# Split of the softmax row scaling between the Vector and GpSimd engines in the attention steps, with a semaphore for each

A Trainium2 kernel in raw Bass, reviewed for correctness before it was run.

## The reference

~~~python
import numpy as np
import jax
import jax.numpy as jnp
def _softmax(x, axis=-1):
    return jax.nn.softmax(x, axis=axis)
def _gelu(x):
    return jax.nn.gelu(x, approximate=True)
def _silu(x):
    return jax.nn.silu(x)
def _sigmoid(x):
    return jax.nn.sigmoid(x)
def _layernorm(x, axis=-1, eps=1e-05):
    m = jnp.mean(x, axis=axis, keepdims=True)
    v = jnp.var(x, axis=axis, keepdims=True)
    return (x - m) / jnp.sqrt(v + eps)
def _scatter_add(tgt, idx, src, axis=0):
    return tgt.at[idx].add(src)
def _segment_sum(src, seg, n):
    return jax.ops.segment_sum(src, seg, n)
kernel_name = 'mk_seq_postln_d1_jaxref_r8_bc7341'
def setup_inputs(seed: int=0):
    np.random.seed(seed)
    _w = jnp.asarray
    def _L0_attn_setup():
        import math
        import jax, jax.numpy as jnp
        import numpy as np
        B, T, C, H, DQK, DV = (2, 256, 128, 16, 64, 64)
        key = jax.random.key(seed)
        ks = jax.random.split(key, 5)
        x = jax.random.normal(ks[0], (B, T, C), dtype=jnp.float32)
        w_q = jax.random.normal(ks[1], (H, DQK, C), dtype=jnp.float32) / math.sqrt(C)
        w_k = jax.random.normal(ks[2], (H, DQK, C), dtype=jnp.float32) / math.sqrt(C)
        w_v = jax.random.normal(ks[3], (H, DV, C), dtype=jnp.float32) / math.sqrt(C)
        w_o = jax.random.normal(ks[4], (DV * H, C), dtype=jnp.float32) / math.sqrt(C)
        return {'x': x, 'w_q': w_q, 'w_k': w_k, 'w_v': w_v, 'w_o': w_o}
    _L0_attn_in = _L0_attn_setup()
    def _L0_ffn_setup():
        import jax, jax.numpy as jnp
        import numpy as np
        H = 128
        I = 128
        E = 8
        key = jax.random.key(seed)
        ks = jax.random.split(key, 8)
        s = 0.02
        x = jax.random.normal(ks[0], (4, 256, H), dtype=jnp.float32)
        Wg = jax.random.normal(ks[1], (H, E), dtype=jnp.float32) * s
        bg = jnp.zeros((E,), dtype=jnp.float32)
        W1 = jax.random.normal(ks[2], (E, H, I), dtype=jnp.float32) * s
        b1 = jnp.zeros((E, I), dtype=jnp.float32)
        W2 = jax.random.normal(ks[3], (E, I, H), dtype=jnp.float32) * s
        b2 = jnp.zeros((E, H), dtype=jnp.float32)
        return {'x': x, 'Wg': Wg, 'bg': bg, 'W1': W1, 'b1': b1, 'W2': W2, 'b2': b2}
    _L0_ffn_in = _L0_ffn_setup()
    _d = {'L0_attn_x': _L0_attn_in['x'], 'L0_attn_w_q': _L0_attn_in['w_q'], 'L0_attn_w_k': _L0_attn_in['w_k'], 'L0_attn_w_v': _L0_attn_in['w_v'], 'L0_attn_w_o': _L0_attn_in['w_o'], 'L0_ffn_Wg': _L0_ffn_in['Wg'], 'L0_ffn_bg': _L0_ffn_in['bg'], 'L0_ffn_W1': _L0_ffn_in['W1'], 'L0_ffn_b1': _L0_ffn_in['b1'], 'L0_ffn_W2': _L0_ffn_in['W2'], 'L0_ffn_b2': _L0_ffn_in['b2']}
    _x0 = _d['L0_attn_x']
    _d['L0_attn_x'] = jax.random.normal(jax.random.fold_in(jax.random.key(seed), 1), (8, 512, 128), dtype=_x0.dtype)
    del _x0
    return _d
def reference(L0_attn_x, L0_attn_w_q, L0_attn_w_k, L0_attn_w_v, L0_attn_w_o, L0_ffn_Wg, L0_ffn_bg, L0_ffn_W1, L0_ffn_b1, L0_ffn_W2, L0_ffn_b2):
    def _L0_attn_ref(x, w_q, w_k, w_v, w_o):
        import math
        import jax, jax.numpy as jnp
        import numpy as np
        B, T, C, H, DQK, DV = (2, 256, 128, 16, 64, 64)
        n, t, c = x.shape
        q = jnp.einsum('ntc,hdc->nhtd', x, w_q)
        k = jnp.einsum('ntc,hdc->nhtd', x, w_k)
        v = jnp.einsum('ntc,hdc->nhtd', x, w_v)
        scale = 1.0 / math.sqrt(w_q.shape[1])
        a = jnp.einsum('nhtd,nhsd->nhts', q, k) * scale
        causal = jnp.arange(t)[:, None] < jnp.arange(t)[None, :]
        a = jnp.where(causal[None, None, :, :], -jnp.inf, a)
        a = jax.nn.softmax(a, axis=3)
        y = jnp.einsum('nhts,nhsd->nthd', a, v).reshape(n, t, -1)
        return y @ w_o
    def _L0_ffn_ref(x, Wg, bg, W1, b1, W2, b2):
        import jax, jax.numpy as jnp
        import numpy as np
        H = 128
        I = 128
        E = 8
        B, S, Hd = x.shape
        xf = x.reshape(-1, Hd)
        logits = xf @ Wg + bg
        gates = jax.nn.softmax(logits, axis=-1)
        idx = jnp.argmax(gates, axis=-1)
        h = jax.nn.gelu(jnp.einsum('th,ehi->tei', xf, W1) + b1, approximate=False)
        y = jnp.einsum('tei,eih->teh', h, W2) + b2
        out = jnp.take_along_axis(y, idx[:, None, None], axis=1)[:, 0, :]
        return out.reshape(B, S, Hd)
    x = L0_attn_x
    x = _layernorm(x + _L0_attn_ref(x, L0_attn_w_q, L0_attn_w_k, L0_attn_w_v, L0_attn_w_o), axis=-1)
    x = _layernorm(x + _L0_ffn_ref(x, L0_ffn_Wg, L0_ffn_bg, L0_ffn_W1, L0_ffn_b1, L0_ffn_W2, L0_ffn_b2), axis=-1)
    return x
_drawn_inputs = setup_inputs
def setup_inputs(seed=0):
    import zlib
    import numpy as np
    out = dict(_drawn_inputs(seed))
    spreads = {'L0_ffn_bg': (0.0, 0.1), 'L0_ffn_b1': (0.0, 0.701), 'L0_ffn_b2': (0.0, 0.1)}
    factors = {}
    for name, (base, spread) in spreads.items():
        noise = np.random.default_rng([zlib.crc32(name.encode()), seed]).standard_normal(out[name].shape)
        drawn = base * np.exp(spread * noise) if base else spread * noise
        out[name] = jnp.asarray(drawn.astype(out[name].dtype))
    for name, factor in factors.items():
        out[name] = (out[name] * factor).astype(out[name].dtype)
    return out
~~~

## The kernel before

This version passed the check below.

Parts that the change does not touch are left out, as marked.

~~~python
from contextlib import ExitStack
import concourse.bass as bass
from concourse import mybir
F32 = mybir.dt.float32
F32R = mybir.dt.float32r
BF16 = mybir.dt.bfloat16
ACT = mybir.ActivationFunctionType
ALU = mybir.AluOpType
AX = mybir.AxisListType
P = 128
MASKED = -1e30
LN_EPS = 1e-5
def layer(nc, x, xT, wq, wk, wv, wo, Wg, bg, W1, W2, b12, out):
    B, C, S = xT.shape
    PAIRS = wq.shape[0]
    E = Wg.shape[1]
    D = P // 2
    NT = S // P
    TILES = B * NT
    STEPS = B * PAIRS
    QSCALE = float(D) ** -0.5
    SUMMED = 3
    PICKED = E - SUMMED
    assert C == P and NT == 4
    with ExitStack() as ctx:
        def sb(name, shape, dt):
            return ctx.enter_context(nc.sbuf_tensor(name, shape, dt))
        def sem(name):
            return ctx.enter_context(nc.semaphore(name))
# ... lines 30 to 44 left out
        def sb1(name, shape, dt):
            return attn.enter_context(nc.sbuf_tensor(name, shape, dt))
# ... lines 47 to 62 left out
        sums = sb1("sums", [P, NT, 2], F32)
        rsums = sb1("rsums", [P, NT, 2], F32)
        z_hi = sb1("z_hi", [P, S], F32R)
        z_lo = sb1("z_lo", [P, S], F32R)
        yT_attn = sb1("yT_attn", [P, S], F32)
        with ExitStack() as setup:
            def sb0(name, shape, dt):
                return setup.enter_context(nc.sbuf_tensor(name, shape, dt))
# ... lines 71 to 74 left out
            xT_raw = sb0("xT_raw", [P, B, S], F32)
        probs = sb1("probs", [P, 2, 2, S], F32)
        pT23_hi = sb1("pT23_hi", [P, 4, 2, 2, P], F32R)
        pT23_lo = sb1("pT23_lo", [P, 4, 2, 2, P], F32R)
# ... lines 79 to 113 left out
        bank = [ctx.enter_context(nc.psum_tensor(f"bank{i}", [P, S], F32)) for i in range(8)]
# ... lines 115 to 134 left out
            return not isinstance(g, int) or 0 <= g < B
        def first(g):
            return isinstance(g, int) and g == 0
        flat = [t[:, :, :].rearrange("p e i -> p (e i)") for t in (w1_raw, w1_hi, w1_lo, w2_raw, w2_hi, w2_lo)]
        experts_weights = ((wg_raw[:, :], wg_halves[:, 0, :], wg_halves[:, 1, :]), tuple(flat[0:3]),
                           (b_raw[:, :], b_halves[:, 0, :], b_halves[:, 1, :]), tuple(flat[3:6]))
        def closes(p, b):
            return isinstance(p, int) and p == 0 and not first(b)
        def attention_steps(engine, step):
            def batch(b, b_next):
                step(b * PAIRS, 0, b, b)
                with engine.Fori(1, PAIRS - 1) as p:
                    step(b * PAIRS + p, p, b, b)
                step(b * PAIRS + PAIRS - 1, PAIRS - 1, b, b_next)
            batch(0, 1)
            with engine.Fori(1, B - 1) as b:
                batch(b, b + 1)
            batch(B - 1, B - 1)
        def transposed(use, half):
            pT23, pT01 = ((pT23_hi, pT01_hi), (pT23_lo, pT01_lo))[half]
            if use < 2:
                return pT23[:, 0:4, use, 1, :]
            if use < 4:
                return pT23[:, 0:3, use - 2, 0, :]
            return pT01[:, 0:2, 0:2, 1, :] if use == 4 else pT01[:, 0, 0:2, 0, :]
        def transposes_of(use):
            t = t_bank[use % 2]
            if use == 4:
                return t[:, :].rearrange("p (j h n) -> p j h n", j=2, h=2)
            blocks = (4, 4, 3, 3, None, 2)[use]
            return t[:, 0:blocks * P].rearrange("p (k n) -> p k n", n=P)
        def expert_slots(engine, slots):
            for g in range(-2, 2):
                slots(g, g % 2)
            with engine.Fori(1, B // 2 - 1) as half:
                for parity in range(2):
                    slots(half * 2 + parity, parity)
            for g in range(B - 2, B + 2):
                slots(g, g % 2)
        wqk_first_loaded = sem("wqk_first_loaded")
        wqk_rest_loaded = sem("wqk_rest_loaded")
        wvo_loaded = sem("wvo_loaded")
        xT_first_loaded = sem("xT_first_loaded")
        xT_rest_loaded = sem("xT_rest_loaded")
        xT_0_loaded = sem("xT_0_loaded")
        x_raw_loaded = sem("x_raw_loaded")
        x_rounded = sem("x_rounded")
        x_split = sem("x_split")
        x_moved = sem("x_moved")
        wqk_moved = sem("wqk_moved")
        wvo_moved = sem("wvo_moved")
        ident_rounded = sem("ident_rounded")
        scaled = sem("scaled")
        tr_rounded = sem("tr_rounded")
        tr_split = sem("tr_split")
        z_psum = sem("z_psum")
        z_rounded = sem("z_rounded")
        z_split = sem("z_split")
        z_used = sem("z_used")
        y_copied = sem("y_copied")
        r1_psum = sem("r1_psum")
        r1_kept = sem("r1_kept")
        pool_zero = sem("pool_zero")
        consts_ready = sem("consts_ready")
        xT_split = sem("xT_split")
        wqk_psum = sem("wqk_psum")
        wqk_rounded = sem("wqk_rounded")
        wqk_split = sem("wqk_split")
        wvo_split = sem("wvo_split")
        half_xT = sem("half_xT")
        g_psum = sem("g_psum")
        g_rounded = sem("g_rounded")
        wvo_psum = sem("wvo_psum")
        wvo_rounded = sem("wvo_rounded")
        g_split = sem("g_split")
        g_joined = sem("g_joined")
        scores_ready = sem("scores_ready")
        negmax_ready = sem("negmax_ready")
        probs_ready = sem("probs_ready")
        tr_psum = sem("tr_psum")
        rsums_ready = sem("rsums_ready")
        stats_ready = sem("stats_ready")
        aggr_ready = sem("aggr_ready")
        meanvar_ready = sem("meanvar_ready")
        w_loaded = sem("w_loaded")
        bg_loaded = sem("bg_loaded")
        b_loaded = sem("b_loaded")
        w_rounded = sem("w_rounded")
        w_split = sem("w_split")
        small_raw = sem("small_raw")
        small_rounded = sem("small_rounded")
        small_split = sem("small_split")
        var1_ready = sem("var1_ready")
        var2_ready = sem("var2_ready")
        pow2_ready = sem("pow2_ready")
        rstd1_ready = sem("rstd1_ready")
        x1_ready = sem("x1_ready")
        x1_kept = sem("x1_kept")
        x1T_psum = sem("x1T_psum")
        x1T_rounded = sem("x1T_rounded")
        x1T_split = sem("x1T_split")
        logits_psum = sem("logits_psum")
        logits_ready = sem("logits_ready")
        argmax_step = sem("argmax_step")
        chosen_ready = sem("chosen_ready")
# ... lines 240 to 330 left out
                store(g - 4)
            for g in range(B - 4, B):
                store(g)
            sp.wait_ge(stored, 16 * B)
        @block.gpsimd
        def _(pool):
            pool.memset(ident[:, :], 0.0).then_inc(pool_zero, 1)
            pool.memset(mask[:, :], 0.0).then_inc(pool_zero, 1)
            pool.memset(zeros[:, :], 0.0).then_inc(pool_zero, 1)
            pool.wait_ge(pool_zero, 3)
            pool.affine_select(out=ident[:, :], in_=ident[:, :], compare_op=ALU.not_equal, fill=1.0, base=0,
                               pattern=[[-1, P]], channel_multiplier=1).then_inc(consts_ready, 1)
            pool.affine_select(out=mask[:, S - P:S], in_=mask[:, S - P:S], compare_op=ALU.is_ge, fill=MASKED, base=0,
                               pattern=[[-1, P]], channel_multiplier=1).then_inc(consts_ready, 1)
            pool.wait_ge(consts_ready, 1)
            pool.tensor_tensor(ident_r[:, :], ident[:, :], zeros[:, 0:P], ALU.add).then_inc(ident_rounded, 1)
            def split_x(b):
                pool.wait_ge(x_raw_loaded, 16 * (b + 1))
                if not first(b):
                    pool.wait_ge(x_moved, 16 * b)
                pool.tensor_tensor(x_next[:, 0, :, :], x_raw[:, :, :], zeros_x, ALU.add).then_inc(x_rounded, 1)
                pool.wait_ge(x_rounded, b + 1)
                pool.tensor_tensor(x_next[:, 1, :, :], x_raw[:, :, :], x_next[:, 0, :, :].bitcast(F32), ALU.subtract
                                   ).then_inc(x_split, 1)
            zeros_x = zeros[:, 0:S].rearrange("p (t c) -> p t c", c=C)
            for b in range(B):
                pool.wait_ge(half_xT, b + 1)
                pool.tensor_tensor(xT_lo[:, b, :], xT_raw[:, b, :], xT_hi[:, b, :].bitcast(F32), ALU.subtract
                                   ).then_inc(xT_split, 1)
                if b == 0:
                    split_x(0)
            def join_g(n):
                pool.wait_ge(g_split, 2 * n + 2)
                pool.tensor_tensor(g_32[:, :, :], g_hi[:, :, :].bitcast(F32), g_lo[:, :, :].bitcast(F32), ALU.add
                                   ).then_inc(g_joined, 1)
            for e in range(E):
                pool.memset(rank[:, e:e + 1], float(E - e)).then_inc(small_raw, 1)
            pool.memset(pick_raw[:, :, :], 0.0).then_inc(small_raw, 1)
            pool.memset(eps[:, :], LN_EPS).then_inc(small_raw, 1)
            pool.memset(minus_half[:, :], -0.5).then_inc(small_raw, 1)
            pool.wait_ge(small_raw, E + 3)
            pool.affine_select(out=pick_raw[:, :, :], in_=pick_raw[:, :, :], compare_op=ALU.not_equal, fill=1.0,
                               base=0, pattern=[[-1, E], [0, P]], channel_multiplier=1).then_inc(small_raw, 1)
            pool.wait_ge(small_raw, E + 4)
            pool.tensor_tensor(pick[:, :, :].rearrange("k e p -> k (e p)"),
                               pick_raw[:, :, :].rearrange("k e p -> k (e p)"), zeros[0:E, :], ALU.add).then_inc(small_rounded, 1)
            join_g(0)
            def scale(g, turn, slot, i, heads):
                pool.wait_ge(rsums_ready, 6 * g + turn)
                for h in heads:
                    row = probs[:, slot, h, 0:(i + 1) * P]
                    pool.tensor_tensor(row, row, rsums[:, i, h:h + 1].broadcast_to([P, (i + 1) * P]), ALU.mult
                                       ).then_inc(scaled, 1)
            def step(g, p, b, b_next):
                scale(g, 1, 0, 3, (0,))
                scale(g, 2, 0, 3, (1,))
                scale(g, 3, 1, 2, (0,))
                scale(g, 4, 1, 2, (1,))
                scale(g, 5, 0, 1, (0, 1))
                scale(g, 6, 1, 0, (0, 1))
                if isinstance(p, int) and p == 0 and (not isinstance(b, int) or b < B - 1):
                    split_x(b + 1)
                join_g(g + 1)
            def first_rstd(tiles, batches):
                pool.wait_ge(meanvar_ready, batches)
                n = tiles.stop - tiles.start
                pool.tensor_tensor(rstd1[:, tiles], meanvar[:, tiles, 1], eps[:, 0:n], ALU.add).then_inc(var1_ready, 1)
                pool.wait_ge(var1_ready, 1)
                pool.tensor_tensor(rstd1[:, tiles], rstd1[:, tiles], minus_half[:, 0:n], ALU.pow
                                   ).then_inc(rstd1_ready, 1)
            attention_steps(pool, step)
            first_rstd(slice(0, TILES), B)
            for n, (raw, hi, lo) in enumerate(experts_weights):
                pool.wait_ge(w_rounded, n + 1)
                pool.tensor_tensor(lo, raw, hi.bitcast(F32), ALU.subtract).then_inc(w_split, 1)
            def products(src, dst, mask, done, spread_at=None):
                for e in range(SUMMED):
                    if spread_at is not None:
                        pool.wait_ge(spread_ready, spread_at + e + 1)
                    for half in range(2):
                        pool.tensor_tensor(dst[half][:, e, :], src[half], mask[:, e, :], ALU.mult).then_inc(done, 1)
            def slots(g, parity):
                if live(g - 2):
                    pool.wait_ge(r2_aggr, g - 1)
                    pool.tensor_tensor(rstd2[:, :], aggr[:, :, 1], eps[:, 0:NT], ALU.add).then_inc(var2_ready, 1)
                    pool.tensor_tensor(shift2[:, :], zeros[:, 0:NT], aggr[:, :, 0], ALU.subtract).then_inc(var2_ready, 1)
                    pool.wait_ge(var2_ready, 2 * (g - 1))
                    pool.tensor_tensor(rstd2[:, :], rstd2[:, :], minus_half[:, 0:NT], ALU.pow).then_inc(pow2_ready, 1)
                    pool.wait_ge(pow2_ready, g - 1)
                    pool.tensor_tensor(shift2[:, :], shift2[:, :], rstd2[:, :], ALU.mult).then_inc(rstd2_ready, 1)
                if live(g + 1):
                    pool.wait_ge(x1T_split, g + 2)
                    if not first(g + 1):
                        pool.wait_ge(h_psum, g + 1)
                    products((x1T_hi[:, 1 - parity, :].bitcast(F32), x1T_lo[:, 1 - parity, :].bitcast(F32)),
                             (m1_hi, m1_lo), spread[:, 1 - parity, :, :], m1_ready, (g + 1) * E)
                if live(g):
                    pool.wait_ge(h_split, g + 1)
                    if not first(g):
                        pool.wait_ge(yT_psum, g)
                    products((h_hi[:, parity, :].bitcast(F32), h_lo[:, parity, :].bitcast(F32)), (m2_hi, m2_lo),
                             spread[:, parity, :, :], m2_ready)
            expert_slots(pool, slots)
        @block.tensor
        def _(pe):
            def three(out_ap, a_hi, a_lo, b_hi, b_lo, **last):
                pe.matmul(out_ap, a_lo, b_hi, start=True, stop=False)
                pe.matmul(out_ap, a_hi, b_lo, start=False, stop=False)
                return pe.matmul(out_ap, a_hi, b_hi, start=False, stop=True)
            def batch_of(t, b, w=slice(0, S)):
                return t[:, bass.ds(b, 1), w].rearrange("p n s -> p (n s)")
            def project_g(n, b):
                pe.wait_ge(wqk_moved, 16 * (n + 1))
                for h in range(2):
                    three(s_bank[0][h][:, :], wqk_now[:, 0, h, :], wqk_now[:, 1, h, :], batch_of(xT_hi, b),
                          batch_of(xT_lo, b)).then_inc(g_psum, 1)
            def scores(slot, i, b, g=None):
                w = (i + 1) * P
                t = slice(i * P, w)
                parts = ((g_lo, xT_hi), (g_hi, xT_lo), (g_hi, xT_hi)) if i else ((g_32, xT_0),)
                for h in range(2):
                    if g is not None:
                        pe.wait_ge(g_split, 2 * g + h + 1)
                    for n, (a, c) in enumerate(parts):
                        last = pe.matmul(s_bank[slot][h][:, 0:w], a[:, h, t], batch_of(c, b, slice(0, w)),
                                         start=(n == 0), stop=(n == len(parts) - 1))
                    last.then_inc(scores_ready, 1)
            def transposes(use, slot, blocks):
                for n, (h, j) in enumerate(blocks):
                    last = pe.transpose(t_bank[use % 2][:, n * P:(n + 1) * P], probs[:, slot, h, j * P:(j + 1) * P],
                                        ident[:, :])
                last.then_inc(tr_psum, 1)
            def z_products(g, src, blocks):
                for j in range(blocks):
                    tiles = slice(1, 2) if j == blocks - 1 else slice(0, 2)
                    out_ap = z_bank[:, :].rearrange("c (h t n) -> c h t n", h=2, t=2)[:, :, tiles, :]
                    hi, lo = (t[:, j, :, tiles, :] for t in src)
                    pe.matmul(out_ap, x_now[:, 1, j, :], hi, start=(j == 0), stop=False)
                    pe.matmul(out_ap, x_now[:, 0, j, :], lo, start=False, stop=False)
                    last = pe.matmul(out_ap, x_now[:, 0, j, :], hi, start=False, stop=(j == blocks - 1))
                last.then_inc(z_psum, 1)
            def y_products(tiles, whole):
                out_ap = y_bank[:, tiles * P:(tiles + 2) * P]
                for h in range(2):
                    z = slice(h * 2 * P, (h + 1) * 2 * P)
                    pe.matmul(out_ap, wvo_now[:, 1, h, :], z_hi[:, z], start=False, stop=False)
                    pe.matmul(out_ap, wvo_now[:, 0, h, :], z_lo[:, z], start=False, stop=False)
                    last = pe.matmul(out_ap, wvo_now[:, 0, h, :], z_hi[:, z], start=False, stop=(whole and h == 1))
                last.then_inc(z_used, 1)
            def residual(b):
                pe.matmul(y_bank[:, :], ident_r[:, :], batch_of(xT_lo, b), start=True, stop=False)
                pe.matmul(y_bank[:, :], ident_r[:, :], batch_of(xT_hi, b), start=False, stop=False)
            def transpose_back(b):
                pe.wait_ge(y_copied, b + 1)
                for i in range(NT):
                    last = pe.transpose(t_bank[0][:, i * P:(i + 1) * P], yT_attn[:, i * P:(i + 1) * P], ident[:, :])
                last.then_inc(r1_psum, 1)
            def finish_23(g):
                pe.wait_ge(z_split, 2 * g - 1)
                pe.wait_ge(wvo_moved, 16 * g)
                y_products(2, False)
                pe.wait_ge(tr_split, 6 * g)
                z_products(g, (pT01_hi, pT01_lo), 2)
            def finish_01(g, whole):
                pe.wait_ge(z_split, 2 * g)
                y_products(0, whole)
            def step(g, p, b, b_next):
                scores(0, 3, b, g)
                if not first(g):
                    finish_23(g)
                scores(1, 2, b)
                pe.wait_ge(scaled, 8 * g + 1)
                if closes(p, b):
                    pe.wait_ge(r1_kept, b)
                elif not isinstance(p, int) or p:
                    pe.wait_ge(r1_kept, b + 1)
                transposes(0, 0, [(0, j) for j in range(4)])
                pe.wait_ge(scaled, 8 * g + 2)
                transposes(1, 0, [(1, j) for j in range(4)])
                scores(0, 1, b)
                pe.wait_ge(scaled, 8 * g + 3)
                pe.wait_ge(tr_split, 6 * g + 1)
                transposes(2, 1, [(0, j) for j in range(3)])
                pe.wait_ge(scaled, 8 * g + 4)
                pe.wait_ge(tr_split, 6 * g + 2)
                transposes(3, 1, [(1, j) for j in range(3)])
                pe.wait_ge(g_joined, g + 1)
                scores(1, 0, b)
                if not first(g):
                    finish_01(g, closes(p, b))
                pe.wait_ge(scaled, 8 * g + 6)
                pe.wait_ge(tr_split, 6 * g + 3)
                transposes(4, 0, [(h, j) for j in range(2) for h in range(2)])
                project_g(g + 1, b_next)
                pe.wait_ge(scaled, 8 * g + 8)
                pe.wait_ge(tr_split, 6 * g + 4)
                transposes(5, 1, [(0, 0), (1, 0)])
                if isinstance(p, int) and p == 0:
                    pe.wait_ge(x_moved, 16 * (b + 1))
                z_products(g, (pT23_hi, pT23_lo), 4)
                if closes(p, b):
                    pe.wait_ge(tr_split, 6 * g + 5)
                    transpose_back(b - 1)
                if isinstance(p, int) and p == 0:
                    residual(b)
            def weight_products(a, c, n, done):
                for h in range(2):
                    r = slice(h * D, (h + 1) * D)
                    for m in range(4):
                        last = pe.matmul(product_bank(done, n, h)[:, m * C:(m + 1) * C], a[r, n * 4 + m, :],
                                         c[r, n * 4 + m, :], start=True, stop=True)
                    last.then_inc(done, 1)
            pe.wait_ge(wqk_first_loaded, 32)
            weight_products(wq_sb, wk_sb, 0, wqk_psum)
            pe.wait_ge(wqk_rest_loaded, 32)
            weight_products(wq_sb, wk_sb, 1, wqk_psum)
            pe.wait_ge(wvo_loaded, 32)
            weight_products(wv_sb, wo_sb, 0, wvo_psum)
            pe.wait_ge(xT_split, 1)
            project_g(0, 0)
            pe.wait_ge(wqk_split, 2)
            weight_products(wv_sb, wo_sb, 1, wvo_psum)
            pe.wait_ge(consts_ready, 2)
            pe.wait_ge(ident_rounded, 1)
            pe.wait_ge(xT_0_loaded, 16)
            pe.wait_ge(xT_split, B)
            pe.wait_ge(wvo_split, 4)
            attention_steps(pe, step)
            finish_23(STEPS)
            finish_01(STEPS, True)
            transpose_back(B - 1)
            def slots(g, parity):
                def chosen_of(k):
                    return chosenT[:, bass.ds(k, 1), :].rearrange("e n s -> e (n s)")
                def expert(out_bank, w, e, m, **when):
                    (w_hi, w_lo), (m_hi, m_lo) = w, m
                    pe.matmul(out_bank[:, :], w_hi[:, e, :], m_lo, start=when["start"], stop=False)
                    pe.matmul(out_bank[:, :], w_lo[:, e, :], m_hi, start=False, stop=False)
                    return pe.matmul(out_bank[:, :], w_hi[:, e, :], m_hi, start=False, stop=when["stop"])
                def bias(half_of, k):
                    pe.matmul(sum_bank[:, :], b_halves[:, 1, half_of], chosen_of(k), start=False, stop=False)
                    return pe.matmul(sum_bank[:, :], b_halves[:, 0, half_of], chosen_of(k), start=False, stop=True)
                def first_layer(picks):
                    for n in picks:
                        if n >= 3:
                            pe.wait_ge(h_picked, g * PICKED + n - 2)
                        elif not first(g) and not first(g - 1) and n == 0:
# ... lines 578 to 646 left out
        def _(act):
            def round_g(n):
                for h in range(2):
                    act.wait_ge(g_psum, 2 * n + h + 1)
                    act.activation(g_hi[:, h, :], s_bank[0][h][:, :], ACT.Copy).then_inc(g_rounded, 1)
            def exps(g, n, slot, i, h):
                w = (i + 1) * P
                act.wait_ge(negmax_ready, 8 * g + n)
                act.activation(probs[:, slot, h, 0:w], s_bank[slot][h][:, 0:w], ACT.Exp, scale=-1.0,
                               bias=negmax[:, i, h:h + 1], accum_out=sums[:, i, h:h + 1]).then_inc(probs_ready, 1)
            def round_transposes(g, use):
# ... lines 658 to 665 left out
            def round_products(n, psum, hi, done):
                for h in range(2):
                    act.wait_ge(psum, 2 * n + h + 1)
                    act.activation(hi(n * 4, h), product_bank(psum, n, h)[:, :].rearrange("p (a c) -> p a c", c=C),
                                   ACT.Copy, scale=QSCALE if psum is wqk_psum else 1.0).then_inc(done, 1)
            act.wait_ge(xT_first_loaded, 16)
            act.activation(xT_hi[:, 0, :], xT_raw[:, 0, :], ACT.Copy).then_inc(half_xT, 1)
# ... lines 673 to 710 left out
            def slots(g, parity):
# ... lines 712 to 734 left out
                        act.activation(spread[:, 1 - parity, e, :], spread_bank[e % 2][:, :], ACT.Copy
                                       ).then_inc(spread_ready, 1)
                if live(g - 2):
                    act.wait_ge(rstd2_ready, g - 1)
                    if not first(g - 2):
                        act.wait_ge(stored, 16 * (g - 2))
                    for i in range(NT):
                        last = act.activation(out_sb[:, i, :], r2[:, i, :], ACT.Identity, bias=shift2[:, i:i + 1],
                                              scale=rstd2[:, i:i + 1])
                    last.then_inc(out_ready, 1)
            expert_slots(act, slots)
        @block.vector
        def _(dve):
            def split_g(n):
                for h in range(2):
                    dve.wait_ge(g_rounded, 2 * n + h + 1)
                    dve.tensor_tensor(g_lo[:, h, :], s_bank[0][h][:, :], g_hi[:, h, :].bitcast(F32), ALU.subtract
                                      ).then_inc(g_split, 1)
            def split_transposes(g, use):
                dve.wait_ge(tr_rounded, 6 * g + use + 1)
                dve.tensor_tensor(transposed(use, 1), transposes_of(use), transposed(use, 0).bitcast(F32), ALU.subtract
                                  ).then_inc(tr_split, 1)
            def split_z(n):
                dve.wait_ge(z_rounded, n)
                dve.tensor_tensor(z_lo[:, :], z_bank[:, :], z_hi[:, :].bitcast(F32), ALU.subtract).then_inc(z_split, 1)
            def wait_for(signal, count, cell):
                dve.wait_ge(signal, count)
                dve.memset(carrier[:, cell:cell + 1], 0.0)
            def split_products(n, psum, rounded, hi, lo, done):
                for h in range(2):
                    dve.wait_ge(rounded, 2 * n + h + 1)
                    dve.scalar_tensor_tensor(out=lo(n * 4, h),
                                             in0=product_bank(psum, n, h)[:, :].rearrange("p (a c) -> p a c", c=C),
                                             scalar=QSCALE if psum is wqk_psum else 1.0, in1=hi(n * 4, h).bitcast(F32),
                                             op0=ALU.mult, op1=ALU.subtract).then_inc(done, 1)
            split_products(0, wqk_psum, wqk_rounded, wqk_hi_of, wqk_lo_of, wqk_split)
            split_products(1, wqk_psum, wqk_rounded, wqk_hi_of, wqk_lo_of, wqk_split)
            split_products(0, wvo_psum, wvo_rounded, wvo_hi_of, wvo_lo_of, wvo_split)
            split_g(0)
            split_products(1, wvo_psum, wvo_rounded, wvo_hi_of, wvo_lo_of, wvo_split)
            dve.memset(carrier[:, 0:1], 0.0).then_inc(r1_kept, 1)
            def mask_scores(g, n, slot, i, heads=(0, 1)):
                w = (i + 1) * P
                for h in heads:
                    s = s_bank[slot][h][:, 0:w]
                    wait_for(scores_ready, 8 * g + 2 * n + h + 1, 5 + 2 * n + h)
                    dve.tensor_tensor_reduce(out=s, in0=s, in1=mask[:, S - w:S], scale=-1.0, scalar=-MASKED,
                                             op0=ALU.add, op1=ALU.min, accum_out=negmax[:, i, h:h + 1]
                                             ).then_inc(negmax_ready, 1)
            def invert_sums(g, probs_count, i, heads):
                dve.wait_ge(probs_ready, 8 * g + probs_count)
                dve.reciprocal(rsums[:, i, heads], sums[:, i, heads]).then_inc(rsums_ready, 1)
            def first_stats(b):
                wait_for(r1_psum, b + 1, 13)
                dve.tensor_copy(x_sb[:, bass.ds(b * NT, NT), :].rearrange("p t c -> p (t c)"), t_bank[0][:, :]
                                ).then_inc(r1_kept, 1)
                wait_for(r1_kept, b + 2, 0)
                for i in range(NT):
                    dve.bn_stats(stats[:, i, :], x_sb[:, b * NT + i, :]).then_inc(stats_ready, 1)
                wait_for(stats_ready, b * NT + NT, 1)
                for i in range(NT):
                    last = dve.bn_aggr(aggr[:, i, :], stats[:, i, :])
                last.then_inc(aggr_ready, 1)
                dve.wait_ge(aggr_ready, b + 1)
                dve.tensor_copy(meanvar[:, bass.ds(b * NT, NT), :], aggr[:, :, :]).then_inc(meanvar_ready, 1)
            def step(g, p, b, b_next):
                if not first(g):
                    split_z(2 * g - 1)
                mask_scores(g, 0, 0, 3)
                invert_sums(g, 1, 3, slice(0, 1))
                invert_sums(g, 2, 3, slice(1, 2))
                mask_scores(g, 1, 1, 2)
                if not first(g):
                    split_z(2 * g)
                invert_sums(g, 3, 2, slice(0, 1))
                split_transposes(g, 0)
                invert_sums(g, 4, 2, slice(1, 2))
                mask_scores(g, 2, 0, 1)
                split_transposes(g, 1)
                invert_sums(g, 6, 1, slice(0, 2))
                split_transposes(g, 2)
                split_transposes(g, 3)
                mask_scores(g, 3, 1, 0)
                invert_sums(g, 8, 0, slice(0, 2))
                split_transposes(g, 4)
                split_g(g + 1)
                split_transposes(g, 5)
                if closes(p, b):
                    first_stats(b - 1)
            attention_steps(dve, step)
            split_z(2 * STEPS - 1)
            split_z(2 * STEPS)
            first_stats(B - 1)
            def pick_outs(k, picks, dst, mask, outs, done):
                for n in picks:
                    e = SUMMED + n
                    if n == 0:
                        dve.wait_ge(outs, k * PICKED + 1)
                        dve.tensor_tensor(dst[:, :], pick_bank[0][:, :], mask[:, e, :], ALU.mult).then_inc(done, 1)
                    else:
                        wait_for(outs, k * PICKED + n + 1, 4 + n)
                        wait_for(done, k * PICKED + n, 8 + n)
                        dve.copy_predicated(dst[:, :], mask[:, e, :].bitcast(mybir.dt.uint16), pick_bank[n % 3][:, :]
                                            ).then_inc(done, 1)
            def add_summed(k, dst, psum, picked, done):
                dve.wait_ge(picked, (k + 1) * PICKED)
                dve.wait_ge(psum, k + 1)
                dve.tensor_tensor(dst[:, :], dst[:, :], sum_bank[:, :], ALU.add).then_inc(done, 1)
            def choose(k):
                dve.wait_ge(logits_psum, k + 1)
                dve.tensor_tensor(logits[:, :, :], logits_bank[:, 0:NT * E].rearrange("p (t e) -> p t e", e=E),
                                  bg_sb[:, :].unsqueeze(1).broadcast_to([P, NT, E]), ALU.add).then_inc(argmax_step, 1)
                dve.wait_ge(argmax_step, 5 * k + 1)
                dve.tensor_reduce(best[:, :], logits[:, :, :], AX.X, ALU.max).then_inc(argmax_step, 1)
                dve.wait_ge(argmax_step, 5 * k + 2)
                dve.tensor_tensor(ranked[:, :, :], logits[:, :, :], best[:, :].unsqueeze(2).broadcast_to([P, NT, E]),
                                  ALU.is_equal).then_inc(argmax_step, 1)
                dve.wait_ge(argmax_step, 5 * k + 3)
                dve.tensor_tensor(ranked[:, :, :], ranked[:, :, :], rank[:, :].unsqueeze(1).broadcast_to([P, NT, E]),
                                  ALU.mult).then_inc(argmax_step, 1)
                dve.wait_ge(argmax_step, 5 * k + 4)
                dve.tensor_reduce(best[:, :], ranked[:, :, :], AX.X, ALU.max).then_inc(argmax_step, 1)
                dve.wait_ge(argmax_step, 5 * k + 5)
                dve.tensor_tensor(chosen[:, :, :], ranked[:, :, :], best[:, :].unsqueeze(2).broadcast_to([P, NT, E]),
                                  ALU.is_equal).then_inc(chosen_ready, 1)
            def slots(g, parity):
                def pick_h(picks):
                    if live(g):
                        if picks[0] == 0:
                            dve.wait_ge(spread_ready, (g + 1) * E)
                            if not first(g):
                                dve.wait_ge(h_ready, g)
                        pick_outs(g, picks, h_pick, spread[:, parity, :, :], h_outs, h_picked)
                def pick_y(picks):
                    if live(g - 1):
                        if picks[0] == 0 and not first(g - 1):
                            dve.wait_ge(back_psum, g - 1)
# ... lines 872 to 903 left out
                if live(g + 2):
# ... lines 905 to 907 left out
                    for i in range(NT):
                        tile = (g + 2) * NT + i
                        last = dve.tensor_scalar(x1_now[:, i, :], x_sb[:, bass.ds(tile, 1), :].rearrange("p n c -> p (n c)"),
                                                 meanvar[:, bass.ds(tile, 1), 0], rstd1[:, bass.ds(tile, 1)],
                                                 ALU.subtract, ALU.mult)
                    last.then_inc(x1_ready, 1)
                if live(g):
# ... lines 915 to 929 left out
def kernel(**inputs):
# ... lines 931 to 936 left out
    B, S, C = x.shape
    H, D, _ = a["attn_w_q"].shape
    E = a["ffn_W1"].shape[0]
# ... lines 940 to 955 left out
    args = [nc.dram_tensor(k, v.shape, _mybir.dt.from_np(v.dtype), kind="ExternalInput").ap() for k, v in arrays.items()]
    out = nc.dram_tensor("out", (B * S, C), _mybir.dt.float32, kind="ExternalOutput").ap()
# ... lines 958 to 961 left out
~~~

## The change

The GpSimd engine scaled all eight probability rows of an attention step, and the TensorE transposes waited on it. The change moves the first row and the four short rows to the Vector engine, which already holds the reciprocals and can apply them with `tensor_scalar` and a per-partition scalar. GpSimd keeps the three long rows in the middle of the step. The single counter `scaled` becomes `scaled_dve` (five per step) and `scaled_pool` (three per step), so each wait is met by one engine's increments.

~~~diff
--- before.py
+++ after.py
@@ -183,9 +183,10 @@
         x_moved = sem("x_moved")
         wqk_moved = sem("wqk_moved")
         wvo_moved = sem("wvo_moved")
         ident_rounded = sem("ident_rounded")
-        scaled = sem("scaled")
+        scaled_dve = sem("scaled_dve")
+        scaled_pool = sem("scaled_pool")
         tr_rounded = sem("tr_rounded")
         tr_split = sem("tr_split")
         z_psum = sem("z_psum")
         z_rounded = sem("z_rounded")
@@ -379,16 +380,13 @@
                 pool.wait_ge(rsums_ready, 6 * g + turn)
                 for h in heads:
                     row = probs[:, slot, h, 0:(i + 1) * P]
                     pool.tensor_tensor(row, row, rsums[:, i, h:h + 1].broadcast_to([P, (i + 1) * P]), ALU.mult
-                                       ).then_inc(scaled, 1)
+                                       ).then_inc(scaled_pool, 1)
             def step(g, p, b, b_next):
-                scale(g, 1, 0, 3, (0,))
                 scale(g, 2, 0, 3, (1,))
                 scale(g, 3, 1, 2, (0,))
                 scale(g, 4, 1, 2, (1,))
-                scale(g, 5, 0, 1, (0, 1))
-                scale(g, 6, 1, 0, (0, 1))
                 if isinstance(p, int) and p == 0 and (not isinstance(b, int) or b < B - 1):
                     split_x(b + 1)
                 join_g(g + 1)
             def first_rstd(tiles, batches):
@@ -498,32 +496,32 @@
                 scores(0, 3, b, g)
                 if not first(g):
                     finish_23(g)
                 scores(1, 2, b)
-                pe.wait_ge(scaled, 8 * g + 1)
+                pe.wait_ge(scaled_dve, 5 * g + 1)
                 if closes(p, b):
                     pe.wait_ge(r1_kept, b)
                 elif not isinstance(p, int) or p:
                     pe.wait_ge(r1_kept, b + 1)
                 transposes(0, 0, [(0, j) for j in range(4)])
-                pe.wait_ge(scaled, 8 * g + 2)
+                pe.wait_ge(scaled_pool, 3 * g + 1)
                 transposes(1, 0, [(1, j) for j in range(4)])
                 scores(0, 1, b)
-                pe.wait_ge(scaled, 8 * g + 3)
+                pe.wait_ge(scaled_pool, 3 * g + 2)
                 pe.wait_ge(tr_split, 6 * g + 1)
                 transposes(2, 1, [(0, j) for j in range(3)])
-                pe.wait_ge(scaled, 8 * g + 4)
+                pe.wait_ge(scaled_pool, 3 * g + 3)
                 pe.wait_ge(tr_split, 6 * g + 2)
                 transposes(3, 1, [(1, j) for j in range(3)])
                 pe.wait_ge(g_joined, g + 1)
                 scores(1, 0, b)
                 if not first(g):
                     finish_01(g, closes(p, b))
-                pe.wait_ge(scaled, 8 * g + 6)
+                pe.wait_ge(scaled_dve, 5 * g + 3)
                 pe.wait_ge(tr_split, 6 * g + 3)
                 transposes(4, 0, [(h, j) for j in range(2) for h in range(2)])
                 project_g(g + 1, b_next)
-                pe.wait_ge(scaled, 8 * g + 8)
+                pe.wait_ge(scaled_dve, 5 * g + 5)
                 pe.wait_ge(tr_split, 6 * g + 4)
                 transposes(5, 1, [(0, 0), (1, 0)])
                 if isinstance(p, int) and p == 0:
                     pe.wait_ge(x_moved, 16 * (b + 1))
@@ -783,8 +781,13 @@
                                              ).then_inc(negmax_ready, 1)
             def invert_sums(g, probs_count, i, heads):
                 dve.wait_ge(probs_ready, 8 * g + probs_count)
                 dve.reciprocal(rsums[:, i, heads], sums[:, i, heads]).then_inc(rsums_ready, 1)
+            def scale(g, turn, slot, i, heads):
+                dve.wait_ge(rsums_ready, 6 * g + turn)
+                for h in heads:
+                    row = probs[:, slot, h, 0:(i + 1) * P]
+                    dve.tensor_scalar(row, row, rsums[:, i, h:h + 1], None, ALU.mult).then_inc(scaled_dve, 1)
             def first_stats(b):
                 wait_for(r1_psum, b + 1, 13)
                 dve.tensor_copy(x_sb[:, bass.ds(b * NT, NT), :].rearrange("p t c -> p (t c)"), t_bank[0][:, :]
                                 ).then_inc(r1_kept, 1)
@@ -801,8 +804,9 @@
                 if not first(g):
                     split_z(2 * g - 1)
                 mask_scores(g, 0, 0, 3)
                 invert_sums(g, 1, 3, slice(0, 1))
+                scale(g, 1, 0, 3, (0,))
                 invert_sums(g, 2, 3, slice(1, 2))
                 mask_scores(g, 1, 1, 2)
                 if not first(g):
                     split_z(2 * g)
@@ -811,12 +815,14 @@
                 invert_sums(g, 4, 2, slice(1, 2))
                 mask_scores(g, 2, 0, 1)
                 split_transposes(g, 1)
                 invert_sums(g, 6, 1, slice(0, 2))
+                scale(g, 5, 0, 1, (0, 1))
                 split_transposes(g, 2)
                 split_transposes(g, 3)
                 mask_scores(g, 3, 1, 0)
                 invert_sums(g, 8, 0, slice(0, 2))
+                scale(g, 6, 1, 0, (0, 1))
                 split_transposes(g, 4)
                 split_g(g + 1)
                 split_transposes(g, 5)
                 if closes(p, b):
~~~

## The check

The check is the build for the chip, then a run in the instruction-level simulator with its race detector on. The run must end, and the outputs must be finite and agree with the reference within bounds. The ways it can end:

A. it passes
B. a data race: two accesses to the same memory (SBUF, PSUM or DRAM) that nothing orders, a PSUM bank conflict among them
C. a semaphore race: a wait that different increments can meet, or an increment or clear that is not ordered with a wait and can change what the wait sees
D. deadlock or hang: instructions wait on each other for ever, whether the build finds the cycle, the simulator stops, or the run times out
E. NaN or inf turns up in an output or on the way
F. wrong values: finite, but they differ from the reference by more than the check allows
G. a read of memory that was never written or still holds another tile's data, or an access out of bounds
H. the build refuses the kernel: no space, an operand or instruction that the hardware rules do not allow, or a check of the builder such as low-precision accumulation
I. the chip stops the program with an error

## The review, before the run

**Counts.** On DVE, turn 1 gives one increment, turn 5 two and turn 6 two, so five per step. PE waits for `5 * g + 1`, `5 * g + 3` and `5 * g + 5`, before uses 0, 4 and 5. On Pool, turns 2, 3 and 4 give one each, and PE waits for `3 * g + 1`, `+ 2` and `+ 3` before uses 1, 2 and 3. Each wait covers the slot and heads that the transposes then read. At g = 63 the totals are 320 and 192. Each semaphore has one incrementing engine, so no wait can be met by a stray increment.

**DVE self-wait.** `dve.wait_ge(rsums_ready, 6 * g + turn)` follows the matching `invert_sums` in DVE program order: first, fifth and sixth of six per step. It can always be met. It also closes the same-engine read-after-write on the [P,1] scalar, a hazard the Trainium skill's "VectorE: DVE Perf Modes" page says program order does not cover.

**Deadlock.** The moved calls add no wait on another engine to DVE. Each `scaled_dve` value depends on the same `rsums_ready` count that Pool needed before. Pool loses three waits. `split_x(b + 1)` now runs after turn 4, but its waits are on x loads and moves. The move can at most need the previous batch's last `z_products`, issued in `finish_23` before the scores that feed turn 3. That adds no cycle.

**`probs`.** ACT writes a row. DVE has waited `probs_ready` 8g+1, 8g+6 or 8g+8 in `invert_sums` before scaling it. Pool gets the same order through `rsums_ready`. DVE and Pool work on disjoint rows.
- Slot 0 is rewritten only after `scores(0, 1, b)`, which PE issues after waiting for `scaled_dve` 5g+1 and `scaled_pool` 3g+1.
- Slot 1 is rewritten after `scores(1, 0, b)`, behind `scaled_pool` 3g+3.
- The next step's scores stand behind 5g+5.

**`rsums`.** Pool's reads of step g reach DVE's next writes through `scaled_pool`, PE, `scores_ready` and the wait in `mask_scores`. DVE's own reads precede its next writes in program order and by the same chain.

**Score banks in PSUM.** PE used `scaled` to know that ACT's `exps` had finished reading a bank.
- `scores(0, 1)` is behind probs 8g+1 and 8g+2.
- `scores(1, 0)` is behind 8g+4.
- `project_g` is behind 5g+3, hence 8g+6.
- The next `scores(1, 2)` is behind 5g+5, hence 8g+8.

Every ordering that came through the old counter survives.

**`g_32`, the least trusted place.** Pool's last scale used to hold `join_g(g + 1)` behind `rsums_ready` 6g+6, and so behind PE's read of `g_32` in `scores(1, 0, b)`. That wait is gone. `join_g(g + 1)` still waits for `g_split` 2g+4. DVE's `split_g(g + 1)` makes those increments after `mask_scores(g, 3, 1, 0)` has waited for `scores_ready` 8g+8. They also depend on `project_g`, which PE issues after that read. The order holds.

**After attention.** Pool goes straight to `first_rstd`, which waits for `meanvar_ready` B, after every DVE step. Pool writes into reused attention memory therefore follow DVE's scaling. Any release signal from PE after the last `transposes(5, ...)` also follows both counters at full value.

**Instruction form.** `tensor_scalar(row, row, rsums[:, i, h:h + 1], None, ALU.mult)` follows the argument order already used for `x1_now`. The scalar is fp32 [P,1], and every operand starts at partition 0. Input and output coincide exactly, so 2×_2P mode with widths 128, 256 and 512 is safe. The shared port with GpSimd only costs time.

**Numerics.** The same fp32 product by the same reciprocal, and `probs` stays F32 for the transposes.

**Build.** There is one more semaphore. Multipliers 3 and 5 are the same kind of expression as the existing `6 * g`. The residual risk is a use of the old name `scaled` in the omitted lines; nothing in the visible ACT or sync code needs it.

A 93%, B 2%, C 1%, D 1%, E 0.3%, F 0.7%, G 0.5%, H 1.3%, I 0.2%.

Forecast: A

## The result

The version passed the check.

## Why

**Counts per step.** DVE makes one `scaled_dve` increment for turn 1, two for turn 5 and two for turn 6. Pool makes one `scaled_pool` increment for each of turns 2, 3 and 4. PE waits for `5 * g + 1`, `+ 3`, `+ 5` and for `3 * g + 1`, `+ 2`, `+ 3`, each before the transposes that read those rows.

**Why two counters.** One shared `scaled` with the old numbers would not have been safe on the code shown.
- DVE's turn 5 needs `scores(0, 1, b)`, which PE issues before it waits for turn 3.
- DVE's turn 5 also stands before `split_transposes(g, 2)` in DVE order, so nothing shown holds it behind Pool's turns 3 and 4 (ACT's order of `exps` and `round_transposes` is left out).
- Turn 1, turn 2 and the two increments of turn 5 already make `8 * g + 4`. With Pool late, PE could then have run uses 2 and 3 on rows not yet scaled.

With one incrementing engine for each counter, a value names a fixed row.

**The scalar on DVE.** `invert_sums` writes `rsums` and `scale` reads it on the same engine. `dve.wait_ge(rsums_ready, 6 * g + turn)` orders the two. Turns 1, 5 and 6 come right after the first, fifth and sixth inversion, so the count can be reached. The numbering is easy to slip on, because the fifth inversion is written `invert_sums(g, 6, 1, slice(0, 2))`, where 6 counts probability rows. A turn of 6 at that place would make DVE wait for its own later inversion, for ever.

**Probability rows.** ACT's rewrite of slot 0 follows `scores(0, 1, b)`, which stands after uses 0 and 1 in PE order. Its rewrite of slot 1 follows `scores(1, 0, b)`, after uses 2 and 3. The next step's `scores(0, 3, ...)` and `scores(1, 2, ...)` come after uses 4 and 5. So both the scaling and the transposes that read a row are finished before ACT writes it again.

**Score banks.** `scaled_pool` 3g+1 stands for `probs_ready` 8g+2, and 3g+3 for 8g+4. `scaled_dve` 5g+3 stands for 8g+6, and 5g+5 for 8g+8. Each is the last ACT read of a bank before PE writes it again.

**`g_32`.** Pool no longer waits for `rsums_ready` 6g+6 before `join_g(g + 1)`. PE's read of `g_32` in `scores(1, 0, b)` is still protected. `join_g` waits for `g_split` 2g+4, which needs `project_g(g + 1, b_next)`, and PE issues that after the read. Had `project_g` stood before `scores(1, 0, b)` in PE order, this chain would not have covered the read; the order would still have held through DVE, where `split_g(g + 1)` stands after the wait for `scores_ready` 8g+8 in `mask_scores(g, 3, 1, 0)`.

**Numerics.** The multiplication is the same, and the row and scalar stay F32.

**Not settled.** The run shows that the whole version passes. No run with one of these waits left out is shown, so each failure described above is not run. The move of `split_x(b + 1)` ahead of turns 5 and 6 also depends on load and move code that is left out. Whether the step became faster is not shown.

## On a chip

The Trainium skill's SBUF page says that a Vector instruction in a 2-port perf mode and a GpSimd instruction exclude each other on a shared port pair; this can cost time on a chip, and no timing is shown. The in-place `tensor_scalar` covers exactly its own input, whereas the skill's measured failure in that mode is a partial overlap; exact coincidence on a chip is not shown here.

## The review in hindsight

The forecast of A was right. The deciding step was to ask what the removed Pool waits had been protecting besides the rows themselves. The review found that `join_g(g + 1)` had been held behind `rsums_ready` 6g+6, then rebuilt the order to PE's read of `g_32` from `g_split` 2g+4, through DVE's earlier wait for `scores_ready` 8g+8 and through `project_g`. It did the same for the score banks, turning each new count back into a `probs_ready` value.

Two places are thinner than they read. For `probs`, "Slot 0 is rewritten only after `scores(0, 1, b)`, which PE issues after waiting for `scaled_dve` 5g+1 and `scaled_pool` 3g+1" names the scaling but not the transposes. The rewrite must also follow uses 0 and 1, and PE order gives that.

The statement that the earlier `split_x` "can at most need the previous batch's last `z_products`" rests on move code that is left out, so it was an inference.

## What to carry to other kernels

When work moves from one engine to another, list everything the old engine's waits ordered, including later instructions on that engine that touch other buffers, and find a new chain for each. When two engines now do what one did, check whether a shared counter could reach a value by a different mix of increments; a counter for each engine lets each value name fixed work, provided that engine's increments come in one fixed order. A value that an engine writes and then reads as a scalar in its own next instruction still needs a wait, at a count reached earlier in that engine's order.
